# A change to a kernel

A Trainium2 kernel in Tile. Each change is traced through the code before it is run; then its result is given, and at the end why.

## The inputs

From the reference program:

~~~python
kernel_name = 'mk_conv_attn_hybrid_d2_conv_nchw256_b1f00c'
~~~

The reference program's inputs, by name, type and shape:

~~~text
x: float32 [4, 256, 64, 64]
L0_conv_w_in: float32 [256, 256]
L0_conv_w_out: float32 [256, 256]
L0_conv_w_gate: float32 [256, 256]
L0_conv_b_gate: float32 [256]
L0_conv_ln_g: float32 [256]
L0_conv_ln_b: float32 [256]
L0_conv_m_in_w: float32 [1024, 256]
L0_conv_m_conv_w: float32 [512, 4]
L0_conv_m_conv_b: float32 [512]
L0_conv_m_xproj_w: float32 [48, 512]
L0_conv_m_dt_w: float32 [512, 16]
L0_conv_m_dt_b: float32 [512]
L0_conv_m_Alog: float32 [512, 16]
L0_conv_m_D: float32 [512]
L0_conv_m_out_w: float32 [256, 512]
L1_attn_W_in: float32 [1160, 256]
L1_attn_conv_w: float32 [640, 4]
L1_attn_conv_b: float32 [640]
L1_attn_dt_bias: float32 [8]
L1_attn_A_log: float32 [8]
L1_attn_Dp: float32 [8]
L1_attn_gnorm_w: float32 [512]
L1_attn_norm_w: float32 [256]
L1_attn_W_out: float32 [256, 512]
L1_ffn_gate_w: float32 [256, 8]
L1_ffn_gate_b: float32 [8]
L1_ffn_w1: float32 [8, 256, 1024]
L1_ffn_b1: float32 [8, 1024]
L1_ffn_w2: float32 [8, 1024, 256]
L1_ffn_b2: float32 [8, 256]
~~~

## The kernel

This version passes the check below. Parts that the changes do not touch are left out, as marked.

~~~python
from contextlib import ExitStack
import concourse.bass as bass
import concourse.tile as tile
from concourse import mybir
from concourse.masks import make_identity
from concourse._compat import with_exitstack
F32 = mybir.dt.float32
U32 = mybir.dt.uint32
AF = mybir.ActivationFunctionType
ALU = mybir.AluOpType
AX = mybir.AxisListType
PSUM = bass.MemoryType.PSUM
DRAM = bass.MemoryType.DRAM
P = 128
T = 256
Q = 128
NS = T // Q
C = 256
DI = 512
KC = C // P
KD = DI // P
NST = 16
DTR = 16
NH = 8
HD = 64
N2 = 64
TAPS = 4
G = 1
DTK = 32
NE = 8
FF = 1024
KF = FF // P
ROW = C + 1
@with_exitstack
def tile_conv_attn_hybrid(ctx: ExitStack, tc: tile.TileContext, a: dict, out: bass.AP, cap: int, st: int):
    nc = tc.nc
    mm = nc.tensor.matmul
    act = nc.scalar.activation
    tt = nc.vector.tensor_tensor
    ts = nc.vector.tensor_scalar
    x = a["x"]
    NB, _, L = x.shape
    NCH = L // T
    NT = NB * L
    NSLOT = NE * cap
    names = iter(range(10**9))
    def nm(s):
        return f"{s}_{next(names)}"
    const = ctx.enter_context(tc.tile_pool(name="const", bufs=1))
    dram1 = ctx.enter_context(tc.tile_pool(name="dram1", bufs=1, space=DRAM))
    t2_d = dram1.tile([NB, C, L], F32, name="t2_d")
    buf_d = dram1.tile([NSLOT, ROW], F32, name="buf_d")
    ans_d = dram1.tile([NSLOT + 1, C], F32, name="ans_d")
    ident = const.tile([P, P], F32, name="ident")
    make_identity(nc, ident)
    dest_all = const.tile([P, NT // P], U32, name="dest_all")
    def column(value):
        t = const.tile([P, 1], F32, name=nm("col"), tag=nm("col"))
        nc.vector.memset(t, value)
        return t
    one_c = column(1.0)
    eps5_c = column(1e-5)
    EPS = 1.1920928955078125e-07
    epsb_c = column(EPS * 1e-5)
    def mixers(es):
        wp = es.enter_context(tc.tile_pool(name="weights", bufs=1))
        dram2 = es.enter_context(tc.tile_pool(name="dram2", bufs=3, space=DRAM))
        wk = es.enter_context(tc.tile_pool(name="work", bufs=1))
        pw = es.enter_context(tc.tile_pool(name="pw", bufs=6, space=PSUM))
        py_p = es.enter_context(tc.tile_pool(name="py", bufs=1, space=PSUM))
        def load(name, eng=nc.sync):
            src = a[name]
            t = wp.tile(list(src.shape), F32, name=f"w_{name}", tag=f"w_{name}")
            eng.dma_start(t, src)
            return t
        def work(shape, tag, bufs=1):
            return wk.tile(shape, F32, name=nm(tag), tag=tag, bufs=bufs)
        def bank():
            return pw.tile([P, 512], F32, name=nm("bank"), tag="w")
        def two(t):
            return t.rearrange("p (m l) -> p m l", m=2)
        def load_x(b, c):
            xin = work([P, KC, T], "xin", 3)
            nc.sync.dma_start(xin, x[b].rearrange("(k p) l -> p k l", p=P)[:, :, c * T : (c + 1) * T])
            return xin
        first_x = load_x(0, 0)
# ... lines 87 to 96 left out
        dt_one = load("dt_one")
        neg_a0 = load("m_Alog")
        m_d = load("m_D")
        m_out = load("m_out_w")
# ... lines 101 to 103 left out
        s_in = load("W_in", nc.scalar)
        s_cw = load("conv_w", nc.scalar)
        s_cb = load("conv_b", nc.scalar)
        s_cwbc = load("conv_w_bc", nc.scalar)
        s_cbbc = load("conv_b_bc", nc.scalar)
# ... lines 109 to 118 left out
        for k in range(KC):
            ts(s_in[:, k], s_in[:, k], s_nw[:, k : k + 1], None, ALU.mult)
        for k in range(KD):
            ts(s_out[:, k], s_out[:, k], s_gn[:, k : k + 1], None, ALU.mult)
        def filled(value, shape, name):
            t = wp.tile(shape, F32, name=name, tag=name)
            nc.gpsimd.memset(t, value)
            return t
        mean_c = filled(1.0 / C, [P, P], "mean_c")
        mean_d = filled(1.0 / DI, [P, P], "mean_d")
        ones = filled(1.0, [P, P], "ones")
        def mask(name, base, cm, step):
            t = wp.tile([P, P], F32, name=name, tag=name)
            nc.gpsimd.affine_select(
                out=t, in_=ones, pattern=[[step, P]], compare_op=ALU.is_ge, fill=0.0, base=base, channel_multiplier=cm
            )
            return t
        upto = mask("upto", 0, -1, 1)
        before = mask("before", -1, -1, 1)
        after = mask("after", -1, 1, -1)
        def diagonal(scales, name):
            rows, n = scales.shape
            t = wp.tile([rows, n, rows], F32, name=name, tag=name)
            for i in range(n):
                nc.gpsimd.tensor_scalar(t[:, i], ident[:rows, :rows], scales[:, i : i + 1], None, ALU.mult)
            return t
        diag_d0 = diagonal(m_d, "diag_d0")
        diag_m = diagonal(m_cw.rearrange("p j k -> p (j k)"), "diag_m")
        diag_d1 = diagonal(s_d, "diag_d1")
        diag_x = diagonal(s_cw.rearrange("p j k -> p (j k)"), "diag_x")
        diag_bc = diagonal(s_cwbc.rearrange("p j k -> p (j k)"), "diag_bc")
        pt_s = pw.tile([P, 512], F32, name="setup_t", tag="w")
        w_nat = wk.tile([P, KC, C], F32, name="w_nat", tag="sq", bufs=1)
        for m in range(KC):
            for k in range(KC):
                nc.tensor.transpose(
                    pt_s[:, (m * KC + k) * P : (m * KC + k + 1) * P], w_in[:, k, m * P : (m + 1) * P], ident
                )
        nc.scalar.copy(w_nat, pt_s.rearrange("p (m l) -> p m l", m=KC))
        pt_s = pw.tile([P, 512], F32, name="setup_g", tag="w")
        for k in range(KC):
            for m in range(KC):
# ... lines 161 to 166 left out
                )
        nc.scalar.copy(w_gate, pt_s.rearrange("p (k g) -> p k g", k=KC))
        w_cen = wp.tile([P, KC, C], F32, name="w_cen", tag="w_cen")
        w_mean = wp.tile([P, KC], F32, name="w_mean", tag="w_mean")
        for k in range(KC):
            nc.vector.tensor_reduce(w_mean[:, k : k + 1], w_in[:, k], AX.X, ALU.add)
        ts(w_mean, w_mean, -1.0 / C, None, ALU.mult)
        for k in range(KC):
            ts(w_cen[:, k], w_in[:, k], w_mean[:, k : k + 1], None, ALU.add)
        w_res = w_in
        for k in range(KC):
            blk = w_res[:, k, k * P : (k + 1) * P]
            tt(blk, blk, ident, ALU.add)
        m_inb = wp.tile([P, 2 * KD], F32, name="m_inb", tag="m_inb")
        pt_s = pw.tile([P, 512], F32, name="setup_b", tag="w")
# ... lines 182 to 187 left out
        rank = wp.tile([P, NE], F32, name="rank", tag="rank")
        nc.gpsimd.iota(rank, pattern=[[-1, NE]], base=NE, channel_multiplier=0, allow_small_or_imprecise_dtypes=True)
        base_slot = wp.tile([P, NE], F32, name="base_slot", tag="base_slot")
# ... lines 191 to 193 left out
        seen = wp.tile([P, NE], F32, name="seen", tag="seen")
        nc.gpsimd.memset(seen, 0.0)
        zrow = 1
        zeros = wp.tile([P, zrow * ROW], F32, name="zeros", tag="zeros")
        nc.gpsimd.memset(zeros, 0.0)
        def clear_rows():
            for r in range(0, NSLOT, P * zrow):
                k = min(zrow, (NSLOT - r) // P)
                nc.scalar.dma_start(
                    buf_d[r : r + P * k, :].rearrange("(p k) w -> p (k w)", p=P), zeros[:, : k * ROW]
                )
            nc.scalar.dma_start(ans_d[NSLOT : NSLOT + 1, :], zeros[0:1, :C])
        SETS = "natural_log_exp_and_others"
        nc.scalar.preload_act_table_set(SETS)
        def silus(*tiles):
            for t in tiles:
                tc.keep_in_program_order(act(t, t, AF.Silu))
            return tc.keep_in_program_order(nc.scalar.preload_act_table_set(SETS))
        def inv_sqrt(dst, src, eps, scale=1.0):
            act(dst, src, AF.Ln, bias=eps, scale=scale)
            act(dst, dst, AF.Exp, scale=-0.5)
        def mean_square(src, mean, nk):
            sq = work([P, nk, T], "sq") if nk == KC else big()
            act(sq, src, AF.Square)
            pv = bank()
            for k in range(nk):
                mm(pv[:, :T], mean, sq[:, k], start=k == 0, stop=k == nk - 1)
            return pv[:, :T]
        def centred(src):
            pm = bank()
            for k in range(KC):
                mm(pm[:, :T], mean_c, src[:, k], start=k == 0, stop=k == KC - 1)
            xc = work([P, KC, T], "xc", 2)
            tt(xc, src, pm[:, None, :T].to_broadcast([P, KC, T]), ALU.subtract)
            return xc, mean_square(xc, mean_c, KC)
        def over_channels(t):
            return t[:, None, :].to_broadcast([P, KC, T])
        def halo(raw, tag, first):
            if first:
                nc.gpsimd.memset(raw[:, :, : TAPS - 1], 0.0)
            else:
                nc.gpsimd.tensor_copy(raw[:, :, : TAPS - 1], carry[tag])
        def keep(raw, tag):
            tail = work([raw.shape[0], raw.shape[1], TAPS - 1], f"tail_{tag}", 2)
            nc.gpsimd.tensor_copy(tail, raw[:, :, T:])
            carry[tag] = tail
        def big(pattern="p (j l) -> p j l", **dims):
            return work([P, KD * T], "big", 4).rearrange(pattern, **(dims or {"l": T}))
        carry = {}
        da_bufs = []
        for i in range(2):
            t = wp.tile([P, KD, T + 1], F32, name=f"da{i}", tag=f"da{i}")
            nc.gpsimd.memset(t[:, :, 0:1], 0.0)
            da_bufs.append(t)
        da_turn = [0]
        class Chunk:
            pass
        def front0(k_):
            first = k_.c == 0
            xin = k_.xin
            pc = two(bank())
            for m in range(KC):
                for k in range(KC):
                    mm(pc[:, m], w_cen[:, k, m * P : (m + 1) * P], xin[:, k], start=k == 0, stop=k == KC - 1)
            pv = mean_square(pc, mean_c, KC)
            k_.pre0 = pre0 = work([P, KC + 2 * KD, T], "pre0", 2)
            pg = two(bank())
            for m in range(KC):
                for k in range(KC):
                    mm(pg[:, m], w_gate[:, k, m * P : (m + 1) * P], xin[:, k], start=k == 0, stop=k == KC - 1)
            yield
            rstd = work([P, T], "rstd")
            inv_sqrt(rstd, pv, eps5_c)
            t = work([P, KC, T], "t")
            tt(t, pc, over_channels(rstd), ALU.mult)
            for k in range(KC):
                act(pre0[:, k], pg[:, k], AF.Identity, bias=b_gate[:, k : k + 1])
            yield
            raw = work([P, KD, TAPS - 1 + T], "raw0")
            halo(raw, "raw0", first)
            for half in range(2):
                for mp in range(2):
                    pi = two(bank())
# ... lines 277 to 294 left out
        def mid0(k_, loaded):
            xs = k_.pre0[:, KC + KD :]
            z = k_.pre0[:, :KC]
            with tc.issue_after(loaded.ins):
                act(z, z, AF.Exp, scale=-1.0)
            act(z, z, AF.Ln, bias=one_c)
            act(z, z, AF.Exp, scale=-1.0)
            rows = DTK + 2 * NST
            pd = bank()
            for k in range(KD):
                mm(pd[:rows, :T], m_xp[:, k], xs[:, k], start=k == 0, stop=k == KD - 1)
            dbl = work([rows, T], "dbl", 2)
            act(dbl, pd[:rows, :T], AF.Identity, bias=dt_one)
            k_.bc_d = dram2.tile([2, NST, T], F32, name=nm("bc_d"), tag="bc_d")
            nc.sync.dma_start(k_.bc_d.rearrange("s n l -> (s n) l"), dbl[DTK:rows])
            yield
            e = big()
            k_.dt = dt = work([P, KD, T], "dt", 2)
            for mp in range(2):
                pp = two(bank())
                for m in range(2):
                    j = mp * 2 + m
                    mm(pp[:, m], m_dtw[:, j * P : (j + 1) * P], dbl[: DTR + 1], start=True, stop=True)
                act(e[:, mp * 2 : mp * 2 + 2], pp, AF.Abs)
                act(dt[:, mp * 2 : mp * 2 + 2], pp, AF.Relu)
            act(e, e, AF.Exp, scale=-1.0)
            yield
            w = big()
            act(w, e, AF.Identity, bias=one_c)
            nc.vector.scalar_tensor_tensor(e, w, -1.0, e, ALU.add, ALU.subtract)
            act(w, w, AF.Ln)
            tt(w, w, e, ALU.subtract)
            tt(dt, dt, w, ALU.add)
            yield
        def scan0(k_):
            first = k_.c == 0
            dt = k_.dt
            xs = k_.pre0[:, KC + KD :]
            u = work([P, KD, T], "u")
            tt(u, dt, xs, ALU.mult)
            py = py_p.tile([P, KD, T], F32, name=nm("py"), tag="py")
            hlast = work([P, NST, KD], "hlast", 2)
            bc = None
            def decays(n):
                da = da_bufs[da_turn[0] % len(da_bufs)]
                da_turn[0] += 1
                for j in range(KD):
                    act(da[:, j, 1:], dt[:, j], AF.Exp, scale=neg_a0[:, j, n : n + 1])
                return da
            after_this = decays(0)
            for n in range(NST):
                if n % G == 0:
                    bc = work([P, 2, G, T], "bc", 3)
                    for s in range(2):
                        nc.sync.dma_start(bc[:, s], k_.bc_d[s, n : n + G, :].partition_broadcast(P))
                da = after_this
                if n + 1 < NST:
                    after_this = decays(n + 1)
                h = work([P, KD, T + 1], "h", 2)
                if first:
                    nc.gpsimd.memset(h[:, :, 0:1], 0.0)
                else:
                    nc.gpsimd.tensor_copy(h[:, :, 0], carry["h"][:, n])
                tt(h[:, :, 1:], u, bc[:, 0, n % G, None, :].to_broadcast([P, KD, T]), ALU.mult)
                flat = h.rearrange("p j l -> p (j l)")
                nc.vector.tensor_tensor_scan(flat, da.rearrange("p j l -> p (j l)"), flat, 0.0, ALU.mult, ALU.add)
                nc.gpsimd.tensor_copy(hlast[:, n], h[:, :, T])
                p = work([P, KD, T], "p", 2)
                tt(p, h[:, :, 1:], bc[:, 1, n % G, None, :].to_broadcast([P, KD, T]), ALU.mult)
                for mp in range(2):
                    mm(py[:, mp * 2 : mp * 2 + 2], ident, p[:, mp * 2 : mp * 2 + 2], start=n == 0, stop=False)
                yield
            carry["h"] = hlast
            for j in range(KD):
                mm(py[:, j], diag_d0[:, j], xs[:, j], start=False, stop=j % 2 == 1)
            k_.g = g = big()
            for mp in range(2):
                sl = slice(mp * 2, mp * 2 + 2)
                tt(g[:, sl], k_.pre0[:, KC + mp * 2 : KC + mp * 2 + 2], py[:, sl], ALU.mult)
        def tail0(k_):
            g, z, xin = k_.g, k_.pre0[:, :KC], k_.xin
            po = two(bank())
            for m in range(KC):
                for k in range(KD):
                    mm(po[:, m], m_out[:, k, m * P : (m + 1) * P], g[:, k], start=k == 0, stop=k == KD - 1)
            tt(z, z, po, ALU.mult)
            yield
            po = two(bank())
            for m in range(KC):
                for k in range(KC):
                    mm(po[:, m], w_res[:, k, m * P : (m + 1) * P], xin[:, k], start=k == 0, stop=False)
                for k in range(KC):
                    mm(po[:, m], w_out[:, k, m * P : (m + 1) * P], z[:, k], start=False, stop=k == KC - 1)
            k_.x1 = x1 = work([P, KC, T], "x1")
            nc.scalar.copy(x1, po)
            yield
        def front1(k_):
            first = k_.c == 0
            x1 = k_.x1
            xc, pv = centred(x1)
            rstd = work([P, T], "rstd")
            inv_sqrt(rstd, pv, eps5_c)
            rboth = work([P, T], "rboth")
            inv_sqrt(rboth, pv, epsb_c, scale=1.0 + EPS)
            xn = work([P, KC, T], "xn")
            tt(xn, xc, over_channels(rboth), ALU.mult)
            k_.res = res = work([P, KC, T], "res1", 2)
            tt(res, xc, over_channels(rstd), ALU.mult)
            tt(res, res, x1, ALU.add)
            yield
            raw = work([P, KD, TAPS - 1 + T], "raw1")
            rbc = work([N2, 2, TAPS - 1 + T], "rbc")
            halo(raw, "raw1", first)
            halo(rbc, "rbc", first)
            k_.pre1 = pre1 = work([P, 2 * KD, T], "pre1")
            for mp in range(2):
                pi = two(bank())
                for m in range(2):
                    o = DI + (mp * 2 + m) * P
                    for k in range(KC):
                        mm(pi[:, m], s_in[:, k, o : o + P], xn[:, k], start=k == 0, stop=k == KC - 1)
                nc.scalar.copy(raw[:, mp * 2 : mp * 2 + 2, TAPS - 1 :], pi)
            pi = two(bank())
            for m in range(2):
                o = 2 * DI + m * N2
                for k in range(KC):
                    mm(pi[:N2, m], s_in[:, k, o : o + N2], xn[:, k], start=k == 0, stop=k == KC - 1)
            nc.scalar.copy(rbc[:, :, TAPS - 1 :], pi[:N2])
            keep(raw, "raw1")
            keep(rbc, "rbc")
            yield
            o = 2 * DI + 2 * N2
            pd = bank()
            for s in range(NS):
                for k in range(KC):
                    mm(
                        pd[:, s * NH : (s + 1) * NH],
                        xn[:, k, s * Q : (s + 1) * Q],
                        s_in[:, k, o : o + NH],
                        start=k == 0,
                        stop=k == KC - 1,
                    )
            v = work([P, NS, NH], "dv", 2)
            tt(v, pd[:, : NS * NH].rearrange("p (s h) -> p s h", s=NS), s_dtb[:, None].to_broadcast([P, NS, NH]), ALU.add)
            k_.dt1 = dt = work([P, NS, NH], "dt1", 2)
            e = work([P, NS, NH], "de", 2)
            w = work([P, NS, NH], "dw", 2)
            act(e, v, AF.Abs)
            act(e, e, AF.Exp, scale=-1.0)
            act(w, e, AF.Identity, bias=one_c)
            nc.vector.scalar_tensor_tensor(e, w, -1.0, e, ALU.add, ALU.subtract)
            act(w, w, AF.Ln)
            tt(w, w, e, ALU.subtract)
            nc.vector.scalar_tensor_tensor(dt, v, 0.0, w, ALU.max, ALU.add)
            k_.da1 = da = work([P, NS, NH], "da1", 2)
            tt(da, dt, neg_a1[:, None].to_broadcast([P, NS, NH]), ALU.mult)
            for mp in range(2):
                pi = two(bank())
                for m in range(2):
                    o = (mp * 2 + m) * P
                    for k in range(KC):
                        mm(pi[:, m], s_in[:, k, o : o + P], xn[:, k], start=k == 0, stop=k == KC - 1)
                nc.scalar.copy(pre1[:, mp * 2 : mp * 2 + 2], pi)
            yield
            k_.bcs = bcs = work([N2, 2, T], "bcs")
            pi = two(bank())
            for m in range(2):
                for k in range(TAPS):
                    mm(pi[:N2, m], diag_bc[:, m * TAPS + k], rbc[:, m, k : k + T], start=k == 0, stop=k == TAPS - 1)
                act(bcs[:, m], pi[:N2, m], AF.Identity, bias=s_cbbc[:, m : m + 1])
            for mp in range(2):
                pi = two(bank())
                for m in range(2):
                    j = mp * 2 + m
                    for k in range(TAPS):
                        mm(pi[:, m], diag_x[:, j * TAPS + k], raw[:, j, k : k + T], start=k == 0, stop=k == TAPS - 1)
                    act(pre1[:, KD + j], pi[:, m], AF.Identity, bias=s_cb[:, j : j + 1])
                yield
        def ssd(k_):
            sz = k_.pre1[:, :KD]
            xs = k_.pre1[:, KD:]
            bcs, dt, da = k_.bcs, k_.dt1, k_.da1
            if k_.c == 0:
                state = work([N2, NH * HD], "state", 2)
                nc.gpsimd.memset(state, 0.0)
                carry["state"] = state
            for s in range(NS):
                sl = slice(s * Q, (s + 1) * Q)
                state = carry["state"]
                cum = big("p (h l) -> p h l", l=Q)
                tt(
                    cum,
                    upto[:, None].to_broadcast([P, NH, Q]),
                    da[:, s, :, None].to_broadcast([P, NH, Q]),
                    ALU.mult,
                )
                decay = big("p (h l) -> p h l", l=Q)
                cdec = work([N2, NH, Q], "cdec")
                hh = NH // 2
                for i in range(2):
                    seg = bank()
                    mm(seg, after, cum[:, i * hh : (i + 1) * hh], start=True, stop=True)
                    act(decay[:, i * hh : (i + 1) * hh], seg.rearrange("p (h l) -> p h l", h=hh), AF.Exp)
                for i in range(2):
                    seg = bank()
                    mm(seg[:N2], ones[:, :N2], cum[:, i * hh : (i + 1) * hh], start=True, stop=True)
                    act(cdec[:, i * hh : (i + 1) * hh], seg[:N2].rearrange("p (h l) -> p h l", h=hh), AF.Exp)
                tt(cdec, cdec, bcs[:, 1, None, sl].to_broadcast([N2, NH, Q]), ALU.mult)
                yield
                pe = bank()
                mm(pe[:, :NH], after, da[:, s], start=True, stop=True)
                mm(pe[:N2, NH : 2 * NH], ones[:, :N2], da[:, s], start=True, stop=True)
                dend = work([P, 2, NH], "dend", 2)
                act(dend[:, 0], pe[:, :NH], AF.Exp)
                act(dend[:N2, 1], pe[:N2, NH : 2 * NH], AF.Exp)
                pg = bank()
                mm(pg[:, :Q], bcs[:, 0, sl], bcs[:, 1, sl], start=True, stop=True)
                gm = work([P, Q], "gm", 2)
                tt(gm, pg[:, :Q], upto, ALU.mult)
                tt(decay, decay, gm[:, None].to_broadcast([P, NH, Q]), ALU.mult)
                px = bank()
                for j in range(KD):
                    nc.tensor.transpose(px[:, j * P : (j + 1) * P], xs[:, j, sl], ident)
                pb = bank()
                nc.tensor.transpose(pb[:, :N2], bcs[:, 0, sl], ident[:N2, :N2])
                bt = work([P, N2], "bt", 2)
                nc.scalar.copy(bt, pb[:, :N2])
                xdt = work([P, NH, HD], "xdt")
                tt(
                    xdt,
                    px.rearrange("p (h d) -> p h d", h=NH),
                    dt[:, s, :, None].to_broadcast([P, NH, HD]),
                    ALU.mult,
                )
                yield
                po = bank().rearrange("p (j l) -> p j l", j=KD)
                def half(h):
                    return po[h % 2 * HD : (h % 2 + 1) * HD, h // 2]
                for j in range(KD):
                    mm(po[:, j], diag_d1[:, j], xs[:, j, sl], start=j == 0, stop=False, skip_group_check=True)
                for h in range(NH):
                    mm(half(h), xdt[:, h], decay[:, h], start=False, stop=False, skip_group_check=True)
                for h in range(NH):
                    mm(
                        half(h),
                        state[:, h * HD : (h + 1) * HD],
                        cdec[:, h],
                        start=False,
                        stop=h == NH - 1,
                        skip_group_check=True,
                    )
                tt(sz[:, :, sl], sz[:, :, sl], po, ALU.mult)
                tt(xdt, xdt, dend[:, 0, :, None].to_broadcast([P, NH, HD]), ALU.mult)
                ph = bank()
                mm(ph[:N2], bt, xdt, start=True, stop=True)
                new = work([N2, NH * HD], "state", 2)
                tt(
                    new.rearrange("p (h d) -> p h d", h=NH),
                    state.rearrange("p (h d) -> p h d", h=NH),
                    dend[:N2, 1, :, None].to_broadcast([N2, NH, HD]),
                    ALU.mult,
                )
                tt(new, new, ph[:N2], ALU.add)
                carry["state"] = new
                yield
        def back1(k_):
            b, c = k_.b, k_.c
            sz = k_.pre1[:, :KD]
            pm = mean_square(sz, mean_d, KD)
            rr = work([P, T], "rr")
            inv_sqrt(rr, pm, eps5_c)
            po = two(bank())
            for m in range(KC):
                for k in range(KD):
                    mm(po[:, m], s_out[:, k, m * P : (m + 1) * P], sz[:, k], start=k == 0, stop=k == KD - 1)
            t2 = work([P, KC, T], "t2")
            tt(t2, po, over_channels(rr), ALU.mult)
            tt(t2, t2, k_.res, ALU.add)
            nc.sync.dma_start(t2_d[b].rearrange("(k p) l -> p k l", p=P)[:, :, c * T : (c + 1) * T], t2)
            yield
            xc, pv = centred(t2)
            rstd = work([P, T], "rstd")
            inv_sqrt(rstd, pv, eps5_c)
            tt(xc, xc, over_channels(rstd), ALU.mult)
            pl = bank()
            for s in range(NS):
                for k in range(KC):
                    mm(
                        pl[:, s * NE : (s + 1) * NE],
                        xc[:, k, s * Q : (s + 1) * Q],
                        g_w[:, k],
                        start=k == 0,
# ... lines 587 to 595 left out
            def small(tag):
                return work([P, NS, NE], tag, 2)
            def per(t):
                return t[:, :, None].to_broadcast([P, NS, NE])
            def along(t):
                return t[:, None].to_broadcast([P, NS, NE])
# ... lines 602 to 648 left out
        def then(*gens):
            for g in gens:
                yield from g
# ... lines 652 to 659 left out
        SILU = 7
        def at(i):
            return chunks[i] if 0 <= i < n_chunks else None
        def run(gen):
            for _ in gen:
                pass
# ... lines 666 to 696 left out
    def experts(es):
        wp = es.enter_context(tc.tile_pool(name="expert_w", bufs=2))
        wk = es.enter_context(tc.tile_pool(name="expert_work", bufs=2))
        pt_p = es.enter_context(tc.tile_pool(name="pt", bufs=2, space=PSUM))
        ph_p = es.enter_context(tc.tile_pool(name="ph", bufs=4, space=PSUM))
        po_p = es.enter_context(tc.tile_pool(name="po", bufs=2, space=PSUM))
        cp = es.enter_context(tc.tile_pool(name="expert_const", bufs=1))
        one_row = cp.tile([1, P], F32, name="one_row")
        nc.vector.memset(one_row, 1.0)
        zero = cp.tile([P, C], F32, name="zero")
        nc.vector.memset(zero, 0.0)
        nj = st // P
        for e in range(NE):
            w1 = wp.tile([P, KC, FF], F32, name=nm("w1"), tag="w1")
            nc.sync.dma_start(w1, a["w1"][e].rearrange("(k p) f -> p k f", p=P))
            w2 = wp.tile([P, KF, C], F32, name=nm("w2"), tag="w2")
            nc.sync.dma_start(w2, a["w2"][e].rearrange("(k p) d -> p k d", p=P))
            b1 = wp.tile([P, KF], F32, name=nm("b1"), tag="b1")
            nc.sync.dma_start(b1, a["b1"][e])
            b2 = wp.tile([1, C], F32, name=nm("b2"), tag="b2")
            nc.sync.dma_start(b2, a["b2"][e : e + 1])
            for r in range(e * cap, (e + 1) * cap, st):
                rows = wk.tile([P, nj, ROW], F32, name=nm("rows"), tag="rows", bufs=3)
                nc.sync.dma_start(rows, buf_d[r : r + st].rearrange("(j p) w -> p j w", p=P))
                xt = wk.tile([P, KC, st], F32, name=nm("xt"), tag="xt")
                for k in range(KC):
                    pt = pt_p.tile([P, st], F32, name=nm("pt"), tag="pt")
# ... lines 724 to 726 left out
                hid = wk.tile([P, KF, st], F32, name=nm("hid"), tag="hid")
                for f in range(KF):
                    ph = ph_p.tile([P, st], F32, name=nm("ph"), tag="ph")
# ... lines 730 to 735 left out
                y = wk.tile([P, nj, C], F32, name=nm("y"), tag="y")
                fixed = wk.tile([P, nj, C], F32, name=nm("fixed"), tag="fixed")
                ok = wk.tile([P, nj, C], U32, name=nm("ok"), tag="ok", bufs=1)
                for j in range(nj):
                    po = po_p.tile([P, C], F32, name=nm("po"), tag="po")
# ... lines 741 to 750 left out
    def combine(es):
        wk = es.enter_context(tc.tile_pool(name="out_work", bufs=3))
        pt_p = es.enter_context(tc.tile_pool(name="out_ps", bufs=6, space=PSUM))
        W = 512
        nj = W // P
        for b in range(NB):
            for c in range(L // W):
                sl = slice(c * W, (c + 1) * W)
                t2 = wk.tile([P, KC, W], F32, name=nm("t2o"), tag="t2o")
                nc.sync.dma_start(t2, t2_d[b].rearrange("(k p) l -> p k l", p=P)[:, :, sl])
                rows = wk.tile([P, nj, C], F32, name=nm("ansrows"), tag="ansrows")
# ... lines 762 to 769 left out
                for k in range(KC):
                    pt = pt_p.tile([P, W], F32, name=nm("pto"), tag="pto")
# ... lines 772 to 778 left out
def layouts(i):
    import numpy as np
    def blocks(w):
        w = np.asarray(w)
        return w.reshape(-1, P, w.shape[1]).transpose(1, 0, 2)
    def cols(v):
        return np.asarray(v).reshape(-1, P).T
    def wide(w):
        pad = np.zeros((w.shape[0], DTK - DTR), w.dtype)
        return np.concatenate([w[:, :DTR], pad, w[:, DTR:]], axis=1)
    def spread(v):
        return np.broadcast_to(np.asarray(v), (P, len(v)))
    l0 = {k[8:]: np.asarray(v) for k, v in i.items() if k.startswith("L0_conv_")}
    at = {k[8:]: np.asarray(v) for k, v in i.items() if k.startswith("L1_attn_")}
    ff = {k[7:]: np.asarray(v) for k, v in i.items() if k.startswith("L1_ffn_")}
    x = np.asarray(i["x"])
    arrays = {
        "x": x.reshape(x.shape[0], x.shape[1], -1),
        "w_in": blocks(l0["w_in"].T),
        "w_gate": blocks(l0["w_gate"].T),
# ... lines 799 to 805 left out
        "m_dt_w": np.concatenate([l0["m_dt_w"].T, l0["m_dt_b"][None]]),
        "dt_one": np.eye(DTK + 2 * NST, dtype=np.float32)[:, DTR : DTR + 1],
        "m_Alog": blocks(l0["m_Alog"]),
        "m_D": cols(l0["m_D"]),
        "m_out_w": blocks(l0["m_out_w"].T),
        "w_out": blocks(l0["w_out"].T),
        "W_in": blocks(at["W_in"].T),
        "conv_w": blocks(at["conv_w"][:DI]),
        "conv_b": cols(at["conv_b"][:DI]),
        "conv_w_bc": at["conv_w"][DI:].reshape(2, N2, TAPS).transpose(1, 0, 2),
        "conv_b_bc": at["conv_b"][DI:].reshape(2, N2).T,
        "dt_bias": spread(at["dt_bias"]),
        "A_log": spread(at["A_log"]),
        "Dp": cols(np.repeat(at["Dp"], HD)),
        "gnorm_w": cols(at["gnorm_w"]),
        "norm_w": cols(at["norm_w"]),
        "W_out": blocks(at["W_out"].T),
        "gate_w": blocks(ff["gate_w"]),
        "gate_b": spread(ff["gate_b"]),
        "w1": ff["w1"],
        "b1": ff["b1"].reshape(NE, KF, P).transpose(0, 2, 1),
        "w2": ff["w2"],
        "b2": ff["b2"],
    }
    return {k: np.ascontiguousarray(v) for k, v in arrays.items()}
def kernel(**inputs):
# ... lines 832 to 834 left out
    given = layouts(inputs)
    nb, _, hh, ww = inputs["x"].shape
    cap = max(1, math.ceil(1.25 * nb * hh * ww / NE))
    nc = bacc.Bacc("TRN2", target_bir_lowering=False, num_devices=1)
    arrays, args = {}, {}
    for name, v in given.items():
        arrays[f"in_{name}_dram"] = v
        args[name] = nc.dram_tensor(
            f"in_{name}_dram", v.shape, mybir.dt.from_np(v.dtype), kind="ExternalInput"
        ).ap()
    out = nc.dram_tensor("out_dram", (nb, C, hh * ww), F32, kind="ExternalOutput").ap()
# ... lines 846 to 850 left out
~~~

## The check

Each version is built for the chip and then run in the instruction-level simulator with its race detector on. The run must end, and the outputs must be finite and agree with the reference within bounds. A version can fail by a data race, a semaphore race, a deadlock, NaN or inf, wrong values, a read of memory that it has not written, or a refusal by the build. The simulator fills memory that was never written with NaN and refuses most reads of bytes that still belong to an earlier tile. Tile gives a tile its slot at its first write; tiles of one tag take their slots in the order in which the code first writes them, while other ready work may be reordered; a deadlock over slots is found when the kernel is built. The race detector takes semaphore waits and drains, with what follows from them, as order. Queue order serves between TensorE's matmuls and transposes, except in the row-tile case below; on another engine it does not order a compute instruction's write after an earlier compute instruction's read, whatever the distance. It also counts as data races, when nothing orders them, two engines on one PSUM bank and 32-partition quadrant, reads included; two matmuls from different row tiles of one tiling mode into one bank and quadrant; and two Pool instructions in which different Q7 cores both read or both write the same 16 partitions, the cores being counted from each operand's start partition. A wait on an engine's compute instruction covers its earlier compute instructions. Most reads of SBUF or PSUM bytes last written under another tensor's name are refused, padding included.

## Change 1, to the kernel above

~~~diff
--- before.py
+++ after.py
@@ -25,7 +25,6 @@
 HD = 64
 N2 = 64
 TAPS = 4
-G = 1
 DTK = 32
 NE = 8
 FF = 1024
@@ -66,7 +65,8 @@
         wp = es.enter_context(tc.tile_pool(name="weights", bufs=1))
         dram2 = es.enter_context(tc.tile_pool(name="dram2", bufs=3, space=DRAM))
         wk = es.enter_context(tc.tile_pool(name="work", bufs=1))
-        pw = es.enter_context(tc.tile_pool(name="pw", bufs=6, space=PSUM))
+        pw = es.enter_context(tc.tile_pool(name="pw", bufs=4, space=PSUM))
+        pu = es.enter_context(tc.tile_pool(name="pu", bufs=1, space=PSUM))
         py_p = es.enter_context(tc.tile_pool(name="py", bufs=1, space=PSUM))
         def load(name, eng=nc.sync):
             src = a[name]
@@ -146,7 +146,7 @@
         diag_m = diagonal(m_cw.rearrange("p j k -> p (j k)"), "diag_m")
         diag_d1 = diagonal(s_d, "diag_d1")
         diag_x = diagonal(s_cw.rearrange("p j k -> p (j k)"), "diag_x")
-        diag_bc = diagonal(s_cwbc.rearrange("p j k -> p (j k)"), "diag_bc")
+        diag_bc = diagonal(s_cwbc, "diag_bc")
         pt_s = pw.tile([P, 512], F32, name="setup_t", tag="w")
         w_nat = wk.tile([P, KC, C], F32, name="w_nat", tag="sq", bufs=1)
         for m in range(KC):
@@ -223,7 +223,7 @@
             pm = bank()
             for k in range(KC):
                 mm(pm[:, :T], mean_c, src[:, k], start=k == 0, stop=k == KC - 1)
-            xc = work([P, KC, T], "xc", 2)
+            xc = work([P, KC, T], "xc")
             tt(xc, src, pm[:, None, :T].to_broadcast([P, KC, T]), ALU.subtract)
             return xc, mean_square(xc, mean_c, KC)
         def over_channels(t):
@@ -242,7 +242,7 @@
         carry = {}
         da_bufs = []
         for i in range(2):
-            t = wp.tile([P, KD, T + 1], F32, name=f"da{i}", tag=f"da{i}")
+            t = wp.tile([P, KD, T], F32, name=f"da{i}", tag=f"da{i}")
             nc.gpsimd.memset(t[:, :, 0:1], 0.0)
             da_bufs.append(t)
         da_turn = [0]
@@ -323,8 +323,13 @@
             act(w, e, AF.Identity, bias=one_c)
             nc.vector.scalar_tensor_tensor(e, w, -1.0, e, ALU.add, ALU.subtract)
             act(w, w, AF.Ln)
-            tt(w, w, e, ALU.subtract)
+            nc.gpsimd.tensor_tensor(dt, dt, e, ALU.subtract)
             tt(dt, dt, w, ALU.add)
+            yield
+            if k_.c:
+                k_.e0 = e0 = work([P, KD, NST], "e0")
+                tt(e0, neg_a0, dt[:, :, 0:1].to_broadcast([P, KD, NST]), ALU.mult)
+                act(e0, e0, AF.Exp)
             yield
         def scan0(k_):
             first = k_.c == 0
@@ -333,37 +338,66 @@
             u = work([P, KD, T], "u")
             tt(u, dt, xs, ALU.mult)
             py = py_p.tile([P, KD, T], F32, name=nm("py"), tag="py")
-            hlast = work([P, NST, KD], "hlast", 2)
-            bc = None
+            hlast = work([P, KD, NST], "hlast", 2)
+            acc = work([P, KD, T], "acc")
+            before_it = carry.get("h")
+            if not first:
+                e0 = k_.e0
             def decays(n):
                 da = da_bufs[da_turn[0] % len(da_bufs)]
                 da_turn[0] += 1
                 for j in range(KD):
-                    act(da[:, j, 1:], dt[:, j], AF.Exp, scale=neg_a0[:, j, n : n + 1])
+                    act(da[:, j, 1:], dt[:, j, 1:], AF.Exp, scale=neg_a0[:, j, n : n + 1])
                 return da
+            def joined(n0, n1):
+                nc.gpsimd.tensor_tensor(e0[:, :, n0:n1], e0[:, :, n0:n1], before_it[:, :, n0:n1], ALU.mult)
+            def add_up(src, start):
+                for mp in range(2):
+                    sl = slice(mp * 2, mp * 2 + 2)
+                    mm(py[:, sl], ident, src[:, sl], start=start, stop=False)
+            if not first:
+                joined(0, NST // 2)
             after_this = decays(0)
             for n in range(NST):
-                if n % G == 0:
-                    bc = work([P, 2, G, T], "bc", 3)
-                    for s in range(2):
-                        nc.sync.dma_start(bc[:, s], k_.bc_d[s, n : n + G, :].partition_broadcast(P))
                 da = after_this
                 if n + 1 < NST:
                     after_this = decays(n + 1)
-                h = work([P, KD, T + 1], "h", 2)
-                if first:
-                    nc.gpsimd.memset(h[:, :, 0:1], 0.0)
+                bc = work([P, 2, T], "bc", 3)
+                for s in range(2):
+                    nc.sync.dma_start(bc[:, s], k_.bc_d[s, n, :].partition_broadcast(P))
+                ub = pu.tile([P, KD, T], F32, name=nm("ub"), tag="ub")
+                tt(ub, u, bc[:, 0, None, :].to_broadcast([P, KD, T]), ALU.mult)
+                if not first:
+                    tt(ub[:, :, 0], ub[:, :, 0], e0[:, :, n], ALU.add)
+                h = work([P, KD, T], "h", 3)
+                nc.vector.tensor_tensor_scan(
+                    h.rearrange("p j l -> p (j l)"),
+                    da.rearrange("p j l -> p (j l)"),
+                    ub.rearrange("p j l -> p (j l)"),
+                    0.0,
+                    ALU.mult,
+                    ALU.add,
+                )
+                nc.scalar.copy(hlast[:, :, n], h[:, :, T - 1])
+                c_n = bc[:, 1, None, :]
+                if n % 3 == 0:
+                    p = work([P, KD, T], "p", 2)
+                    for mp in range(2):
+                        sl = slice(mp * 2, mp * 2 + 2)
+                        nc.gpsimd.tensor_tensor(p[:, sl], h[:, sl], c_n.to_broadcast([P, 2, T]), ALU.mult)
+                    add_up(p, n == 0)
+                elif n == 1:
+                    tt(acc, h, c_n.to_broadcast([P, KD, T]), ALU.mult)
                 else:
-                    nc.gpsimd.tensor_copy(h[:, :, 0], carry["h"][:, n])
-                tt(h[:, :, 1:], u, bc[:, 0, n % G, None, :].to_broadcast([P, KD, T]), ALU.mult)
-                flat = h.rearrange("p j l -> p (j l)")
-                nc.vector.tensor_tensor_scan(flat, da.rearrange("p j l -> p (j l)"), flat, 0.0, ALU.mult, ALU.add)
-                nc.gpsimd.tensor_copy(hlast[:, n], h[:, :, T])
-                p = work([P, KD, T], "p", 2)
-                tt(p, h[:, :, 1:], bc[:, 1, n % G, None, :].to_broadcast([P, KD, T]), ALU.mult)
-                for mp in range(2):
-                    mm(py[:, mp * 2 : mp * 2 + 2], ident, p[:, mp * 2 : mp * 2 + 2], start=n == 0, stop=False)
+                    p = work([P, KD, T], "p", 2)
+                    tt(p, h, c_n.to_broadcast([P, KD, T]), ALU.mult)
+                    for mp in range(2):
+                        sl = slice(mp * 2, mp * 2 + 2)
+                        nc.gpsimd.tensor_tensor(acc[:, sl], acc[:, sl], p[:, sl], ALU.add)
+                if n == 1 and not first:
+                    joined(NST // 2, NST)
                 yield
+            add_up(acc, False)
             carry["h"] = hlast
             for j in range(KD):
                 mm(py[:, j], diag_d0[:, j], xs[:, j], start=False, stop=j % 2 == 1)
@@ -403,7 +437,7 @@
             tt(res, res, x1, ALU.add)
             yield
             raw = work([P, KD, TAPS - 1 + T], "raw1")
-            rbc = work([N2, 2, TAPS - 1 + T], "rbc")
+            rbc = work([P, 1, TAPS - 1 + T], "rbc")
             halo(raw, "raw1", first)
             halo(rbc, "rbc", first)
             k_.pre1 = pre1 = work([P, 2 * KD, T], "pre1")
@@ -414,12 +448,11 @@
                     for k in range(KC):
                         mm(pi[:, m], s_in[:, k, o : o + P], xn[:, k], start=k == 0, stop=k == KC - 1)
                 nc.scalar.copy(raw[:, mp * 2 : mp * 2 + 2, TAPS - 1 :], pi)
-            pi = two(bank())
-            for m in range(2):
-                o = 2 * DI + m * N2
-                for k in range(KC):
-                    mm(pi[:N2, m], s_in[:, k, o : o + N2], xn[:, k], start=k == 0, stop=k == KC - 1)
-            nc.scalar.copy(rbc[:, :, TAPS - 1 :], pi[:N2])
+            pi = bank()[:, :T]
+            o = 2 * DI
+            for k in range(KC):
+                mm(pi, s_in[:, k, o : o + P], xn[:, k], start=k == 0, stop=k == KC - 1)
+            nc.scalar.copy(rbc[:, 0, TAPS - 1 :], pi)
             keep(raw, "raw1")
             keep(rbc, "rbc")
             yield
@@ -456,12 +489,11 @@
                         mm(pi[:, m], s_in[:, k, o : o + P], xn[:, k], start=k == 0, stop=k == KC - 1)
                 nc.scalar.copy(pre1[:, mp * 2 : mp * 2 + 2], pi)
             yield
-            k_.bcs = bcs = work([N2, 2, T], "bcs")
-            pi = two(bank())
-            for m in range(2):
-                for k in range(TAPS):
-                    mm(pi[:N2, m], diag_bc[:, m * TAPS + k], rbc[:, m, k : k + T], start=k == 0, stop=k == TAPS - 1)
-                act(bcs[:, m], pi[:N2, m], AF.Identity, bias=s_cbbc[:, m : m + 1])
+            k_.bcs = bcs = work([P, T], "bcs")
+            pi = bank()[:, :T]
+            for k in range(TAPS):
+                mm(pi, diag_bc[:, k], rbc[:, 0, k : k + T], start=k == 0, stop=k == TAPS - 1)
+            act(bcs, pi, AF.Identity, bias=s_cbbc)
             for mp in range(2):
                 pi = two(bank())
                 for m in range(2):
@@ -474,8 +506,13 @@
             sz = k_.pre1[:, :KD]
             xs = k_.pre1[:, KD:]
             bcs, dt, da = k_.bcs, k_.dt1, k_.da1
+            hh = NH // 2
+            cc = work([P, T], "cc")
+            for g in range(2):
+                nc.sync.dma_start(cc[g * N2 : (g + 1) * N2], bcs[N2:])
+            halves = [slice(g * N2, (g + 1) * N2) for g in range(2)]
             if k_.c == 0:
-                state = work([N2, NH * HD], "state", 2)
+                state = work([P, hh, HD], "state", 2)
                 nc.gpsimd.memset(state, 0.0)
                 carry["state"] = state
             for s in range(NS):
@@ -489,34 +526,33 @@
                     ALU.mult,
                 )
                 decay = big("p (h l) -> p h l", l=Q)
-                cdec = work([N2, NH, Q], "cdec")
-                hh = NH // 2
                 for i in range(2):
                     seg = bank()
                     mm(seg, after, cum[:, i * hh : (i + 1) * hh], start=True, stop=True)
                     act(decay[:, i * hh : (i + 1) * hh], seg.rearrange("p (h l) -> p h l", h=hh), AF.Exp)
-                for i in range(2):
-                    seg = bank()
-                    mm(seg[:N2], ones[:, :N2], cum[:, i * hh : (i + 1) * hh], start=True, stop=True)
-                    act(cdec[:, i * hh : (i + 1) * hh], seg[:N2].rearrange("p (h l) -> p h l", h=hh), AF.Exp)
-                tt(cdec, cdec, bcs[:, 1, None, sl].to_broadcast([N2, NH, Q]), ALU.mult)
+                seg = bank()
+                for g, hs in enumerate(halves):
+                    mm(seg[hs], ones[:, :N2], cum[:, g * hh : (g + 1) * hh], start=True, stop=True)
+                cdec = work([P, hh, Q], "cdec")
+                act(cdec, seg.rearrange("p (h l) -> p h l", h=hh), AF.Exp)
+                tt(cdec, cdec, cc[:, None, sl].to_broadcast([P, hh, Q]), ALU.mult)
                 yield
                 pe = bank()
                 mm(pe[:, :NH], after, da[:, s], start=True, stop=True)
-                mm(pe[:N2, NH : 2 * NH], ones[:, :N2], da[:, s], start=True, stop=True)
-                dend = work([P, 2, NH], "dend", 2)
-                act(dend[:, 0], pe[:, :NH], AF.Exp)
-                act(dend[:N2, 1], pe[:N2, NH : 2 * NH], AF.Exp)
+                for g, hs in enumerate(halves):
+                    mm(pe[hs, NH : NH + hh], ones[:, :N2], da[:, s, g * hh : (g + 1) * hh], start=True, stop=True)
+                dend = work([P, NH + hh], "dend", 2)
+                act(dend, pe[:, : NH + hh], AF.Exp)
                 pg = bank()
-                mm(pg[:, :Q], bcs[:, 0, sl], bcs[:, 1, sl], start=True, stop=True)
-                gm = work([P, Q], "gm", 2)
+                mm(pg[:, :Q], bcs[:N2, sl], cc[:N2, sl], start=True, stop=True)
+                gm = work([P, Q], "gm")
                 tt(gm, pg[:, :Q], upto, ALU.mult)
                 tt(decay, decay, gm[:, None].to_broadcast([P, NH, Q]), ALU.mult)
                 px = bank()
                 for j in range(KD):
                     nc.tensor.transpose(px[:, j * P : (j + 1) * P], xs[:, j, sl], ident)
                 pb = bank()
-                nc.tensor.transpose(pb[:, :N2], bcs[:, 0, sl], ident[:N2, :N2])
+                nc.tensor.transpose(pb[:, :N2], bcs[:N2, sl], ident[:N2, :N2])
                 bt = work([P, N2], "bt", 2)
                 nc.scalar.copy(bt, pb[:, :N2])
                 xdt = work([P, NH, HD], "xdt")
@@ -534,27 +570,18 @@
                     mm(po[:, j], diag_d1[:, j], xs[:, j, sl], start=j == 0, stop=False, skip_group_check=True)
                 for h in range(NH):
                     mm(half(h), xdt[:, h], decay[:, h], start=False, stop=False, skip_group_check=True)
-                for h in range(NH):
-                    mm(
-                        half(h),
-                        state[:, h * HD : (h + 1) * HD],
-                        cdec[:, h],
-                        start=False,
-                        stop=h == NH - 1,
-                        skip_group_check=True,
-                    )
+                order = (0, 5, 1, 4, 2, 7, 3, 6)
+                for h in order:
+                    hs, q = halves[h // hh], h % hh
+                    mm(half(h), state[hs, q], cdec[hs, q], start=False, stop=h == order[-1], skip_group_check=True)
                 tt(sz[:, :, sl], sz[:, :, sl], po, ALU.mult)
-                tt(xdt, xdt, dend[:, 0, :, None].to_broadcast([P, NH, HD]), ALU.mult)
-                ph = bank()
-                mm(ph[:N2], bt, xdt, start=True, stop=True)
-                new = work([N2, NH * HD], "state", 2)
-                tt(
-                    new.rearrange("p (h d) -> p h d", h=NH),
-                    state.rearrange("p (h d) -> p h d", h=NH),
-                    dend[:N2, 1, :, None].to_broadcast([N2, NH, HD]),
-                    ALU.mult,
-                )
-                tt(new, new, ph[:N2], ALU.add)
+                tt(xdt, xdt, dend[:, :NH, None].to_broadcast([P, NH, HD]), ALU.mult)
+                ph = bank()[:, : hh * HD].rearrange("p (h d) -> p h d", h=hh)
+                for g, hs in enumerate(halves):
+                    mm(ph[hs], bt, xdt[:, g * hh : (g + 1) * hh], start=True, stop=True)
+                new = work([P, hh, HD], "state", 2)
+                tt(new, state, dend[:, NH:, None].to_broadcast([P, hh, HD]), ALU.mult)
+                tt(new, new, ph, ALU.add)
                 carry["state"] = new
                 yield
         def back1(k_):
@@ -812,8 +839,8 @@
         "W_in": blocks(at["W_in"].T),
         "conv_w": blocks(at["conv_w"][:DI]),
         "conv_b": cols(at["conv_b"][:DI]),
-        "conv_w_bc": at["conv_w"][DI:].reshape(2, N2, TAPS).transpose(1, 0, 2),
-        "conv_b_bc": at["conv_b"][DI:].reshape(2, N2).T,
+        "conv_w_bc": at["conv_w"][DI:],
+        "conv_b_bc": at["conv_b"][DI:][:, None],
         "dt_bias": spread(at["dt_bias"]),
         "A_log": spread(at["A_log"]),
         "Dp": cols(np.repeat(at["Dp"], HD)),
~~~

### Trace

1. Hunks in order.
- `G` removed.
- PSUM pools: `pw` 6 to 4 slots, new `pu` with one slot.
- `diag_bc` built from `s_cwbc`, now [128, 4].
- `xc` 2 slots to 1.
- `da_bufs` width T+1 to T.
- `mid0`: `dt -= e` on GpSimd; new `e0` [P, KD, NST].
- `scan0`: new `acc`, `ub` (PSUM), `joined`, `add_up`; `h` [P, KD, T] with 3 slots; `hlast` transposed.
- `front1`: `rbc` [128, 1, 259], `bcs` [128, 256].
- `ssd`: new `cc` by DMA; `state`, `cdec`, `dend`, `ph` split over partition halves; state matmuls reordered; `gm` 1 slot.
- `layouts`: `conv_w_bc` [128, 4], `conv_b_bc` [128, 1].

2. PSUM space. `pw` is 4 banks. `ub` is 4·256·4 = 4096 B, 2 banks. `py` is 2 banks. The total is 8 of 8 banks, so it fits exactly.

3. Do four `w` slots suffice? Inside `front0`, `pc`, `pv` and `pg` are live across a `yield`, which is 3 slots. In `ssd`, `pe`, `pg`, `px`, `pb` are each consumed before the next `yield`. `ph` is read by `tt(new, new, ph, ALU.add)` while `po` has already been read. The interleaving of the generators (lines 652 to 696) is left out, so a slot deadlock can be neither shown nor excluded. The same holds for the one-slot `xc` and `e0`.

4. SBUF per partition. Growth: `acc` 4096, `h` 12288 − 8224 = +4064, `cc` 1024, `e0` 256, `diag_bc` from 8·64·4 = 2048 to 4·128·4 = 2048. Shrinkage: `xc` 2048, `rbc` about 1036, `bcs` 1024, `state` 2·1024, `cdec` 2048, `gm` 512. Net is about +700 B. The total cannot be formed, as the weight loads are left out.

5. `mid0` values. Before: dt + (ln w − e). After: (dt − e) + ln w. These are equal up to rounding. `dt` and `e` are SBUF tiles, legal for GpSimd.

6. The scan. Column 0 of each `da` block is set by `memset(t[:, :, 0:1], 0.0)` and never rewritten, since `decays` writes `da[:, j, 1:]` from `dt[:, j, 1:]`. At each j boundary of the flat scan h = 0·prev + ub[0], so blocks stay separate. The carried term is exp(A·dt[0])·h_prev: `e0` is formed in `mid0`, multiplied by `before_it` in `joined`, and added into `ub[:, :, 0]`. `joined(0, 8)` precedes n = 0, and `joined(8, 16)` at n = 1 precedes n = 8. `k_.e0` exists when `k_.c` is nonzero, which matches `not first`. `before_it` is the previous `hlast`, the other of 2 slots.

7. `ub` operands. VectorE writes fp32 into PSUM, which is legal. `tt(ub[:, :, 0], ub[:, :, 0], e0[:, :, n], ALU.add)` has one PSUM input. The scan reads `da` from SBUF and `ub` from PSUM, again one PSUM input. Only VectorE touches `ub`, so no second engine meets those banks.

8. Accumulating over n. Trips 0, 3, 6, 9, 12, 15 go through `add_up(p, n == 0)`. Trip 1 first writes `acc`. Trips 2, 4, 5, 7, 8, 10, 11, 13, 14 add into it. That is 6 + 1 + 9 = 16 states. `py[:, sl]` is 512 columns, a full bank, so `start=True` at n = 0 opens each bank once. `add_up(acc, False)` and the `diag_d0` matmuls then accumulate onto set bits.

9. New Pool instructions. Every operand (`p[:, sl]`, `h[:, sl]`, `c_n`, `acc`, `e0`, `before_it`, `dt`, `e`) starts at partition 0 and spans 128, so the same core serves the same 16 partitions in each instruction. The cross-core rule is not triggered.

10. `front1`. Columns 1024..1151 of `s_in` give B on partitions 0..63 and C on 64..127. `conv_w[DI:]` has the same row order, and `diagonal` gives [128, 4, 128]. `bcs` is written whole by `act(bcs, pi, AF.Identity, bias=s_cbbc)`. The `silus` call that receives `k_.bcs` is in the left-out lines.

11. `cc`. Both halves are filled from `bcs[N2:]` before the first read, so all 128 partitions hold C. `bcs[:N2, sl]` and `cc[:N2, sl]` both start at partition 0.

12. `seg[hs]`, `pe[hs, NH : NH + hh]`, `ph[hs]`. Their operands start at partition 0 in both halves, so there is one row tile; outputs go to partitions 0..63 and 64..127. The Trainium skill, "PSUM — Partial Sum Buffer", states that `first_mm` clears bits, not data, over the bank on the written quadrants. `pe[:, :NH]` keeps its data and is not accumulated again. Columns 0..11 of `pe` are written on all 128 partitions before `act(dend, pe[:, : NH + hh], AF.Exp)`. Heads 0..3 sit low and 4..7 high in `cdec`, `dend[:, NH:]`, `ph` and `state` alike, so the values agree.

13. The state matmuls. `po` is one `bank()`. `half(h)` is partitions (h%2)·64 onward, column block h//2. `state[hs, q]` and `cdec[hs, q]` have K = 64 and start at partition 0 for h < 4 and at 64 for h ≥ 4. The Trainium skill, "TensorE: Matmul & The Clock Gate", states that the row tile follows the operands' start partition. In the passing version all eight started at partition 0. By `order`:
- h=0: row 0, quadrants 0-1, block 0
- h=5: row 64, quadrants 2-3, block 2
- h=1: row 0, quadrants 2-3, block 0
- h=4: row 64, quadrants 0-1, block 2
- h=2: row 0, quadrants 0-1, block 1
- h=7: row 64, quadrants 2-3, block 3
- h=3: row 0, quadrants 2-3, block 1
- h=6: row 64, quadrants 0-1, block 3

14. Do two row tiles meet on one bank and quadrant? h=0 and h=5 use disjoint quadrants. h=5 and h=1 are neighbours with rows 64 and 0, both 64×64 tiles, both writing quadrants 2-3 of the `po` bank. h=4 and h=2 do the same on quadrants 0-1, and h=7 and h=3 on 2-3. The different column blocks do not help: the conflict is counted by bank and quadrant.

15. Does anything order them? The check accepts queue order between TensorE instructions except across row tiles. No other engine's instruction, drain or wait is written between the eight matmuls, and `po` is read only afterwards by `tt(sz[:, :, sl], sz[:, :, sl], po, ALU.mult)`. A wait of h=1 on `state` or `cdec` is a wait on another engine and says nothing of h=5's completion. The PSUM page states that software must synchronise different row tiles on one bank, and that such writes raise a collision. The pair is unordered in the first `ssd` call, at s = 0.

16. Weighing. The row-tile conflict of steps 13 to 15 is present on every schedule once the kernel runs, and matches the detector's stated rule. A slot deadlock from `pw`, `xc` or `e0`, or an SBUF overflow, would come earlier at build, but neither follows from the printed lines. The forecast is a data race on the `po` bank between matmuls of rows 0 and 64, most plainly h=5 against h=1.

Verdict before the run: it fails with a data race (chance of passing: 9 in 100).

### Result

The version failed with a data race.

~~~text
PsumBankConflict: PSUM bank conflict (core 0): PE WRITE(bank_240_1412) and the earlier PE WRITE(bank_240_1412) both use PSUM bank 0, partitions 64-95, and nothing orders them: the earlier instruction is PE instruction #291 and engine PE is only synchronized with PE instructions through #273. PSUM collision: two Tensor Engine matmuls from different row tiles (stationary operands at SBUF partitions 64 and 0, tiling mode 64x64) write the same PSUM bank quadrant (partitions 64-127 and 64-127) without ordering. The PE array runs different row tiles of one tiling mode concurrently; on trn2 this is NRT error 1004 (PSUM_COLLISION) at 4 or more fp32 columns per matmul and silently wrong sums at 1-2 columns.
Prior Instruction I-1426 :  PE Matmult out=[dt.float32@bank_240_1412_set+33024:[[512, 64], [1, 128]]] in=[dt.float32@cdec_216_1327_set+32896:[[512, 64], [1, 128]], dt.float32@state_210_1313_set+16448:[[256, 64], [1, 64]]] start_tensor_calc=False stop_tensor_calc=False tile_size=(64, 64) tile_position=(64, 64) 
Current Instruction I-1427 :  PE Matmult out=[dt.float32@bank_240_1412_set+32768:[[512, 64], [1, 128]]] in=[dt.float32@cdec_216_1327_set+128:[[512, 64], [1, 128]], dt.float32@state_210_1313_set+64:[[256, 64], [1, 64]]] start_tensor_calc=False stop_tensor_calc=False tile_size=(64, 64) tile_position=(0, 64) 
~~~

## Trying a fix

Steps 13 to 15 found it: I-1426 is h=5, rows from 64, and I-1427 is h=1, rows from 0; both write `bank_240_1412`, partitions 64-127, unordered. Heads 0-3 use only blocks 0-1, heads 4-7 blocks 2-3, so each row tile can take its own bank.

~~~diff
--- before.py
+++ after.py
@@ -564,16 +564,18 @@
                 )
                 yield
-                po = bank().rearrange("p (j l) -> p j l", j=KD)
-                def half(h):
-                    return po[h % 2 * HD : (h % 2 + 1) * HD, h // 2]
-                for j in range(KD):
-                    mm(po[:, j], diag_d1[:, j], xs[:, j, sl], start=j == 0, stop=False, skip_group_check=True)
-                for h in range(NH):
-                    mm(half(h), xdt[:, h], decay[:, h], start=False, stop=False, skip_group_check=True)
-                order = (0, 5, 1, 4, 2, 7, 3, 6)
-                for h in order:
-                    hs, q = halves[h // hh], h % hh
-                    mm(half(h), state[hs, q], cdec[hs, q], start=False, stop=h == order[-1], skip_group_check=True)
-                tt(sz[:, :, sl], sz[:, :, sl], po, ALU.mult)
+                for g, hs in enumerate(halves):
+                    po = bank().rearrange("p (j l) -> p j l", j=KD)
+                    js = slice(g * 2, g * 2 + 2)
+                    heads = range(g * hh, (g + 1) * hh)
+                    def half(h):
+                        return po[h % 2 * HD : (h % 2 + 1) * HD, h // 2]
+                    for j in range(g * 2, g * 2 + 2):
+                        mm(po[:, j], diag_d1[:, j], xs[:, j, sl], start=j == g * 2, stop=False, skip_group_check=True)
+                    for h in heads:
+                        mm(half(h), xdt[:, h], decay[:, h], start=False, stop=False, skip_group_check=True)
+                    for h in heads:
+                        q = h % hh
+                        mm(half(h), state[hs, q], cdec[hs, q], start=False, stop=h == heads[-1], skip_group_check=True)
+                    tt(sz[:, js, sl], sz[:, js, sl], po[:, js], ALU.mult)
                 tt(xdt, xdt, dend[:, :NH, None].to_broadcast([P, NH, HD]), ALU.mult)
                 ph = bank()[:, : hh * HD].rearrange("p (h d) -> p h d", h=hh)
~~~

Each `po` now receives 64-row matmuls from one row tile only, and its first `diag_d1` matmul opens the bank on all quadrants. `po[:, js]` reads only written blocks. Each half is read before the next `po` is written in the code, so no half needs two of the four `pw` slots at once. The extra allocation could still upset the left-out interleaving, and a later fault in the new scan may show; both seem less likely than a pass. Chance of passing: 79 in 100.

The patched version passed the check.

The run passed, as forecast; the patched version was not run on a chip. It confirms that the second `bank()` for `po` in each pass of the loop over `s` upset neither the slots nor the values. The patch cures the fault and keeps the split over partition halves. It gives up the change's alternating `order`, so row-0 and row-64 state matmuls no longer stand side by side, and splits one product into two. The printed code shows no other place to mend.

## Why change 1 failed

The rule is in the message, and the Trainium skill, "PSUM — Partial Sum Buffer", agrees: matmuls of different row tiles of one tiling mode that write one bank and quadrant with nothing to order them raise error 1004 at 4 or more fp32 columns. These have 128, so the fault is one that a chip can meet, not only a finding of the check. In the original kernel all eight state matmuls took operands from partition 0, one row tile, for which queue order serves.

The trace in hindsight. The deciding steps were 13 to 15, and they hold. The numbers that step 4 lists hold on a recount: growth of 9440 B less shrinkage of 8716 B gives 724 B. A further 108 B was omitted (`da_bufs` 32, `dend` 32, `tail_rbc` 24, `s_cwbc` 16, `s_cbbc` 4), which leaves 616 B before padding, in line with "about +700 B". Steps 3, 4 and 10 rested on left-out lines. The failing run reached the simulator, so neither a slot deadlock nor an SBUF overflow arose at build. The pairs h=4/h=2 and h=7/h=3 were not reported. The patched version has none of the three pairs: its two row tiles write their state products to different `po` tiles, so they share no bank while both tiles are live, even where the quadrants agree.

To carry over. When a change moves the operands of matmuls with K below 128 to another start partition, list for each matmul into a shared PSUM bank its tiling mode, its operand start partition and its output quadrants. For two different row tiles of one tiling mode on one bank and quadrant, the TensorE queue is not enough order. The K = 128 matmuls are of another mode, and in the patched version they still share each `po` with the K = 64 ones. Give each row tile its own bank, or order the two by a wait; the order in which the matmuls are written does not do it.
